# A change to a kernel

A Trainium2 kernel in raw Bass. Each change is traced through the code before it is run; then its result is given, and at the end why.

## The inputs

From the reference program:

~~~python
kernel_name = 'mk_xattn_seq_d4_seqx_r8_4fb54e'
~~~

The reference program's inputs, by name, type and shape:

~~~text
x: float32 [16, 128, 256]
ctx_2048: float32 [16, 128, 256]
mask_BxS2_ik0: int32 [16, 128]
mask_1x1xSxS2_fc1: float32 [1, 1, 128, 128]
mask_Bx1xSxS2_ff1: float32 [16, 1, 128, 128]
L0_xattn_Wq: float32 [16, 128]
L0_xattn_bq: float32 [16]
L0_xattn_Wk: float32 [16, 128]
L0_xattn_bk: float32 [16]
L0_xattn_Wv: float32 [128, 128]
L0_xattn_bv: float32 [128]
L1_xattn_q_w: float32 [256, 256]
L1_xattn_q_b: float32 [256]
L1_xattn_kv_w: float32 [256, 512]
L1_xattn_kv_b: float32 [512]
L1_xattn_out_w: float32 [256, 256]
L1_xattn_out_b: float32 [256]
L1_xattn_postnorm_w: float32 [256]
L1_xattn_mlp_w1: float32 [256, 1024]
L1_xattn_mlp_b1: float32 [1024]
L1_xattn_mlp_w2: float32 [1024, 256]
L1_xattn_mlp_b2: float32 [256]
L2_xattn_ln1_scale: float32 [256]
L2_xattn_ln1_offset: float32 [256]
L2_xattn_wq1: float32 [256, 2048]
L2_xattn_bq1: float32 [2048]
L2_xattn_wk1: float32 [256, 2048]
L2_xattn_bk1: float32 [2048]
L2_xattn_wv1: float32 [256, 2048]
L2_xattn_bv1: float32 [2048]
L2_xattn_wo1: float32 [2048, 256]
L2_xattn_bo1: float32 [256]
L2_xattn_bias_k1: float32 [1, 1, 16, 128]
L2_xattn_bias_v1: float32 [1, 1, 16, 128]
L2_xattn_ln2_scale: float32 [256]
L2_xattn_ln2_offset: float32 [256]
L2_xattn_wq2: float32 [256, 2048]
L2_xattn_bq2: float32 [2048]
L2_xattn_wk2: float32 [256, 2048]
L2_xattn_bk2: float32 [2048]
L2_xattn_wv2: float32 [256, 2048]
L2_xattn_bv2: float32 [2048]
L2_xattn_wo2: float32 [2048, 256]
L2_xattn_bo2: float32 [256]
L2_xattn_bias_k2: float32 [1, 1, 16, 128]
L2_xattn_bias_v2: float32 [1, 1, 16, 128]
L2_xattn_ln_mlp_scale: float32 [256]
L2_xattn_ln_mlp_offset: float32 [256]
L2_xattn_w_fc1: float32 [256, 1024]
L2_xattn_b_fc1: float32 [1024]
L2_xattn_w_fc2: float32 [1024, 256]
L2_xattn_b_fc2: float32 [256]
L3_xattn_ln1_s: float32 [256]
L3_xattn_ln1_b: float32 [256]
L3_xattn_w_qkv: float32 [256, 768]
L3_xattn_b_qkv: float32 [768]
L3_xattn_w_ao: float32 [256, 256]
L3_xattn_b_ao: float32 [256]
L3_xattn_ln2_s: float32 [256]
L3_xattn_ln2_b: float32 [256]
L3_xattn_w_q: float32 [256, 256]
L3_xattn_b_q: float32 [256]
L3_xattn_w_kv: float32 [256, 512]
L3_xattn_b_kv: float32 [512]
L3_xattn_w_co: float32 [256, 256]
L3_xattn_b_co: float32 [256]
L3_xattn_ln3_s: float32 [256]
L3_xattn_ln3_b: float32 [256]
L3_xattn_w1: float32 [256, 1024]
L3_xattn_b1: float32 [1024]
L3_xattn_w2: float32 [1024, 256]
L3_xattn_b2: float32 [256]
~~~

## The kernel

This version passes the check below. Parts that the changes do not touch are left out, as marked.

~~~python
from contextlib import ExitStack
import concourse.bass as bass
from concourse import mybir
F32 = mybir.dt.float32
F32R = mybir.dt.float32r
I32 = mybir.dt.int32
ALU = mybir.AluOpType
ACT = mybir.ActivationFunctionType
AX = mybir.AxisListType
P = 128
B, S, D = 16, 128, 256
DC = D // P
GB = 4
G = B // GB
T = GB * S
# ... lines 16 to 18 left out
QH = 4
H2, K2 = 16, 128
HG = 4
# ... lines 22 to 28 stand in the diff
L3_MLP3_SLACK, L3_MLP3_RATE = 4, 2.3
COLUMNS = {"L1_xattn_q_b": 2, "L1_kv_b_k": 2, "L1_kv_b_v": 2, "L1_xattn_postnorm_w": 2, "L1_xattn_mlp_b1": 8}
for _i in "12":
# ... lines 32 to 37 left out
class Slot:
    def __init__(self, t, full=None, empty=None):
        self.t, self.full, self.empty, self.after = t, full, empty, None
        self.taken, self.uses, self.fills, self.freed = False, 0, 0, None
class Use:
    def __init__(self, slot):
        self.slot, self.t, self.n, self.before, self.after = slot, slot.t, slot.uses, slot.freed, slot.after
class Ring:
    def __init__(self, slots):
        self.slots, self.n = list(slots), 0
    def full(self):
        return all(s.taken for s in self.slots)
    def spare(self):
        return not self.full()
    def take(self):
        assert not self.full(), "the ring is too short"
        while self.slots[self.n % len(self.slots)].taken:
            self.n += 1
        slot = self.slots[self.n % len(self.slots)]
        self.n += 1
        use = Use(slot)
        slot.taken, slot.uses = True, slot.uses + 1
        return use
# ... lines 61 to 69 left out
def run(stages):
    while True:
        try:
            next(stages)
        except StopIteration as end:
            return end.value
# ... lines 76 to 85 left out
        self.order, self.place, self.counts, self.sems, self.use, self.info = [], {}, {}, {}, {}, {}
    def emit(self, stage, *key, **info):
        n = self.counts.get(stage, 0)
        self.counts[stage] = n + 1
        assert (stage, *key) not in self.place, (stage, key)
        self.place[(stage, *key)] = n + 1
        self.order.append((stage, key))
        self.info[(stage, *key)] = info
    def sem(self, name):
        if name not in self.sems:
            self.sems[name] = self.ctx.enter_context(self.nc.semaphore(name.replace(".", "_").replace(":", "_")))
        return self.sems[name]
    def done(self, name, *key):
        stage = name.split(".")[1].split(":")[0]
        return self.sem(name), self.place[(stage, *key)]
    def event(self, ev):
        if ev is None:
            return None, 0
        if ev[0] == "full":
            u = self.use[ev[1:]]
            return u.slot.full, u.fill
        if ev[0] == "empty":
            u = self.use[ev[1:]]
            return u.slot.empty, u.n + 1
        if ev[0] == "dma":
            return self.sem(ev[1]), ev[2]
        return self.done(*ev)
# ... lines 113 to 117 left out
    def slot(self, ring, *key):
        self.use[key] = ring.take()
    def free(self, *key, by=None):
        slot = self.use[key].slot
        slot.taken, slot.freed = False, by
# ... lines 123 to 131 left out
    def wait_ge(self, sem, value):
        if value > 0 and self.made.get(sem.name, 0) < value:
            self.eng.wait_ge(sem, value)
            self.made[sem.name] = value
def f32(ap):
    return ap.bitcast(F32)
def matmul_split(e, out, st, mv, start, stop, check=True):
# ... lines 139 to 142 left out
PHASES = ("l0", "l1", "l2a", "l3")
class Kernel:
    def __init__(self, nc, ctx, a, out):
        self.nc, self.ctx, self.a, self.out = nc, ctx, a, out
# ... lines 147 to 153 stand in the diff
        return Ring([Slot(self.sb(f"{name}{i}", shape, dt, scope)) for i in range(n)])
    def banks(self, *ids):
        return Ring([self.bank_slots[i] for i in ids])
    def cols(self, name):
        at = 0
        for n, c in COLUMNS.items():
            if n == name:
                return self.columns[:, at:at + c]
            at += c
        raise KeyError(name)
# ... lines 164 to 166 left out
    def load_weight(self, name, src, engine, view=None):
        pl, w = self.pl, self.wts[name]
# ... lines 169 to 182 left out
    def norm(self, u, g, src, src_done, gain, shift, rms, eps, dst, after=None, split=True):
        pl = self.pl
        yield from pl.until(self.xn)
        pl.slot(self.xn, "xn", u)
        self.norms[u] = dict(split=split, g=g, src=src, src_done=src_done, gain=gain, shift=shift, rms=rms, eps=eps, dst=dst, st=self.st,
                             xn_stage=self.xn_stage, last=self.last_norm.get(id(self.st)))
        self.last_norm[id(self.st)] = u
        for half in range(2):
            pl.emit("norm_stats", u, half)
            yield
        pl.emit("norm_var", u)
        yield
        yield from self.pause()
        pl.emit("norm_rstd", u)
        yield
        yield from self.pause()
        stage = self.norms[u]["xn_stage"]
        yield
        yield from self.pause()
        for half in range(2):
            pl.emit(stage.split(".")[1], u, half)
            yield
        if after is not None:
            after()
        if split:
            yield from pl.until(self.ntmp)
            pl.slot(self.ntmp, "ntmp", u)
        yield
        yield from self.pause()
# ... lines 212 to 218 stand in the diff
                pl.emit("norm_split", u, c)
        pl.free("xn", u, by=("full", "norm_tr", u, DC - 1))
        if not split:
            yield from self.pause()
            return ("empty", "norm_tr", u, DC - 1)
        pl.free("ntmp", u, by=("dve.norm_split", u, DC - 1))
        yield
# ... lines 226 to 241 stand in the diff
            yield
    def bias_rows(self, key, g, bias, *events):
        self.pl.emit("x_bias", key, g=g, bias=bias, events=events)
# ... lines 245 to 250 left out
        return ("empty", kind, src, 1)
    def project_cols(self, p, w, off, src, src_done, bias, dst, dst_key):
        pl = self.pl
# ... lines 254 to 260 stand in the diff
    def project_rows(self, p, w, off, src, src_done, dst_key):
        pl = self.pl
        for h in range(2):
# ... lines 264 to 272 left out
        return dict(st=self.sb(name + "_st", [P, GB, 6], F32, scope), mv=self.sb(name + "_mv", [P, GB, 2], F32, scope),
                    rs=self.sb(name + "_rs", [P, 5, GB], F32, scope))
    def plan(self):
        nc, a, pl = self.nc, self.a, self.pl
# ... lines 277 to 287 left out
        self.bank_slots = [Slot(t, pl.sem(f"pe.bank_full:{i}"), pl.sem(f"any.bank_empty:{i}")) for i, t in enumerate(tiles)]
        self.four_slot = Slot(self.ps_four, pl.sem("pe.four_full"), pl.sem("any.four_empty"))
        self.high_slot = Slot(self.ps_high, pl.sem("pe.high_full"), pl.sem("any.high_empty"))
        pl.emit("const")
        for phase in (self.plan_l0_l1, self.plan_l2_attention, self.plan_l3):
            with ExitStack() as scope:
                phase(scope)
        for g in range(G):
            pl.emit("store", g, after=self.x_done[g])
    def plan_l0_l1(self, scope):
        pl, a = self.pl, self.a
# ... lines 299 to 310 stand in the diff
        with ExitStack() as raw_scope:
            for n, k, m in (("w2", FC, D), ("w1", DC, F)):
                self.mlp_raw["l1", n] = self.sb("l1_raw_" + n, [P, k, m], F32, raw_scope)
# ... lines 314 to 317 left out
        self.wts["l1_wq"] = dict(t=sb("l1_wq", [P, 2, DC, D], F32R))
# ... lines 319 to 324 left out
        self.barrier("l1")
        self.plan_l1(scope)
    def plan_l0(self, scope):
        pl, a = self.pl, self.a
# ... lines 329 to 333 left out
        scores, tr, acc, misc = self.banks(0, 1), self.banks(2, 3), self.banks(4, 5), self.banks(6, 7)
# ... lines 335 to 395 left out
    def plan_l1(self, scope):
        pl = self.pl
        self.phase, self.xn_stage = "l1", "act.norm_xa"
# ... lines 399 to 405 stand in the diff
        vv = [self.ring(f"l1_vv{i}", 1, [P, GB, 2, D], F32, scope) for i in range(2)]
        mask_i, keys = self.ring("l1_mask_i", 1, [P, GB, S], I32, scope), self.ring("l1_keys", 2, [P, GB, S], F32R, scope)
        self.mt, self.vv = [x.t for x in mt.slots], [x.slots[0].t for x in vv]
        four, high = Ring([self.four_slot]), Ring([self.high_slot])
        low = self.bank_slots[0:4]
        over = self.tr = self.misc = self.side = self.banks(0, 1, 2, 3)
        bk1, pw, b1 = (self.cols(n) for n in ("L1_kv_b_k", "L1_xattn_postnorm_w", "L1_xattn_mlp_b1"))
# ... lines 413 to 417 left out
        begun, ready, h_done = {}, {}, {}
        def begin(g):
            t = ("l1", g)
            yield from pl.until(xs)
            pl.slot(xs, "xs", t)
# ... lines 423 to 429 stand in the diff
            yield from pl.until(keys)
            pl.slot(mask_i, "mask_i", g)
            pl.slot(keys, "keys", g)
            pl.emit("l1_mask_load", g)
# ... lines 434 to 447 stand in the diff
            for i, (src, done) in enumerate(((("ctx", g), None), (("xs", t), begun[g]["xs_done"]))):
                yield from pl.until(vv[i])
# ... lines 450 to 460 left out
        def heads(n):
            g = n // GB
            pl.slot(qp, "qp", n)
            pl.slot(kp, "kp", n)
            pl.emit("l1_heads", n, **begun[g])
            if n % GB == GB - 1:
                pl.free("qT", ("l1", g), by=("pool.l1_heads", n))
        def maxima(n, j):
            g = n // GB
            if j == 0:
                pl.slot(mt, "mt", n)
            pl.bank((four, high)[j], "four", n, "max", j)
# ... lines 473 to 478 stand in the diff
                pl.free("kT", ("l1", g), by=("full", "four", n, "max", 1))
                pl.free("keys", g, by=("full", "four", n, "max", 1))
# ... lines 481 to 512 left out
        def end(g):
# ... lines 514 to 519 left out
            for h in range(2):
                yield from pl.until(self.side)
                pl.bank(self.side, "out32", t, h)
                pl.emit("out32", t, h, w=self.l1_out_w, over=("pool.l1_ao", g * GB + GB - 1))
                pl.free("out32", t, h)
# ... lines 525 to 541 stand in the diff
                                            for g in range(1, G)))
        due = 0.0
        def fill(n):
# ... lines 545 to 551 left out
        for n in range(B + 1):
# ... lines 553 to 559 left out
            fill(n)
            if n < B:
                maxima(n, 1)
# ... lines 563 to 568 stand in the diff
                over_v(n - 1, 0)
                over_v(n - 1, 1)
# ... lines 571 to 596 stand in the diff
        for i, (n, k, m) in enumerate((("w2", FC, D), ("w1", DC, F))):
            self.mlp_w[phase, n] = self.sb(f"{phase}_{n}", [P, 2, k, m], F32R, scope), before[2 + i]
    def mlp_weights(self, phase, landed, parts=(("w1", 0), ("w2", 0), ("w1", 1), ("w2", 1))):
# ... lines 600 to 602 left out
    def mlp_input(self, u, m, hs_done):
        pl = self.pl
        yield from pl.until(self.mhs)
        pl.slot(self.mhs, "mhs", m)
        for c in range(DC):
# ... lines 608 to 616 stand in the diff
                pl.bank(self.misc, "up3", m, k)
                pl.emit("up3", m, k)
            if k == FC - 1:
                pl.free("mhs", m, by=("full", "up3", m, k))
            if k == 2:
                for i in range(2):
                    yield from pl.until(self.side)
                    pl.bank(self.side, "side", m, i)
            if k >= 2:
                pl.emit("down3", m, k - 2)
                pl.free("hid3", m, k - 2, by=("pe.down3", m, k - 2))
                yield
            if k < FC:
                pl.slot(self.hid3, "hid3", m, k)
# ... lines 631 to 638 stand in the diff
        sb = lambda n, s, dt=F32: self.sb(n, s, dt, scope)
        shapes = {**{k: [P, 2, DC, HG * K2] for k in ("wq", "wk", "wv")}, "wo": [P, 2, HG, D]}
        second = {k: Slot(sb(f"l2_{k}1", s, F32R)) for k, s in shapes.items()}
# ... lines 642 to 652 left out
        self.xn = self.ntmp = self.staging = staging
        V = self.ring("l2_V", 2, [P, GB, HG * K2], F32, scope)
# ... lines 655 to 657 left out
        self.st = self.norm_tiles("l2a", scope)
        self.tr, acc, proj, score_ring = self.banks(2, 3), self.banks(4, 5), self.banks(6, 7), self.banks(0, 1)
# ... lines 660 to 662 left out
        wslots, h_done = {}, {}
# ... lines 664 to 789 left out
        self.xn = self.ntmp = Ring([Slot(spare.t[:, 2 * i:2 * i + 2, :].rearrange("p b n -> p (b n)")) for i in range(2)])
        for k in shapes:
            W[k].slots[0].freed = ("dve.mlp_w", "l1", "w2", 1)
        self.slack = L2_SLACK
# ... lines 794 to 797 left out
        self.slack = 0
        self.xn = self.ntmp = staging
        spare.freed = ("dve.norm_split", ("l2a", 0, 2), DC - 1)
        for slot in (*second.values(), *late):
# ... lines 802 to 823 left out
        pl, a = self.pl, self.a
        self.phase, self.xn_stage = "l3", "act.norm_xa"
        sb = lambda n, s, dt=F32: self.sb(n, s, dt, scope)
        cols = {n: self.cols("L3_xattn_" + n)
                for n in ("ln1_s", "ln1_b", "ln2_s", "ln2_b", "ln3_s", "ln3_b", "b_qkv", "b_q", "b_kv", "b1")}
# ... lines 829 to 836 left out
        self.work = self.xn = self.staging = self.ring("l3_work", 2, [P, GB * D], F32, scope)
# ... lines 838 to 840 left out
        self.st = self.norm_tiles("l3", scope)
        hsr = self.ring("l3_hs", 2, [P, DC * T], F32, scope)
        qp, kT = self.ring("l3_qp", 2, [P, DC, 2, GB, S], F32, scope), self.ring("l3_kT", 2, [P, DC, GB, 1, S], F32, scope)
# ... lines 844 to 847 left out
        four, over = Ring([self.four_slot]), self.banks(4, 5, 6, 7)
        self.tr = self.misc = self.side = self.banks(*range(8))
        begun, ready, h_done = {}, {}, {}
# ... lines 851 to 1009 left out
        sm, pt = self.ring("l3_sm", 2, [P, 16, S], F32, attention), self.ring("l3_pt", 2, [P, 4, 4 * S], F32, attention)
        MS = self.ring("l3_mask2_", 2, [P, 2, GB, S], F32, attention)
        for slot in (*sm.slots, *pt.slots, *MS.slots):
            slot.freed = last
        self.xn_stage = "act.norm_xa"
        pl.emit("four_taken", "l3", emptied=[(slot.empty, slot.uses) for slot in self.bank_slots[0:4]])
        self.tr = self.misc = self.side = over
        self.slack = L3_SLACK
# ... lines 1018 to 1051 left out
        self.xn_stage = "dve.norm_xn"
        pl.emit("four_given", "l3", emptied=[(self.four_slot.empty, self.four_slot.uses)])
        self.tr = self.misc = self.side = self.banks(*range(8))
        self.slack = L3_MLP3_SLACK
# ... lines 1056 to 1064 left out
        nm = self.norms[u]
# ... lines 1066 to 1075 left out
    def sync_program(self, e):
        pl, a, q = self.pl, self.a, Queue(e)
        sem, use = pl.sem, pl.use
# ... lines 1079 to 1120 left out
        def l2_w_load(k, at, hg):
            u, n = use["l2_staging", k, at, hg], str(at + 1)
            q.wait_ge(*pl.event(u.before))
            if k == "wo":
                src = a["L2_xattn_wo" + n][hg * HG * K2:(hg + 1) * HG * K2, :].rearrange("(c p) n -> p c n", p=P)
                dst = u.t[:].rearrange("p (c n) -> p c n", c=HG)
            else:
                src = a[f"L2_xattn_{k}{n}"].rearrange("(c p) n -> p c n", p=P)[:, :, hg * HG * K2:(hg + 1) * HG * K2]
                dst = u.t[:].rearrange("p (c n) -> p c n", c=DC)
# ... lines 1130 to 1153 left out
        stages = dict(const=const, l0_loads=l0_loads, l1_loads=l1_loads, load_group=load_group, w_kv_load=w_kv_load,
# ... lines 1155 to 1157 left out
                      phase=lambda name: self.phase_start(q, e, name))
# ... lines 1159 to 1161 left out
        q.wait_ge(sem("sp.store"), 16 * G)
        e.nop()
    def gpsimd_program(self, e):
        pl, q = self.pl, Queue(e)
        sem, use = pl.sem, pl.use
# ... lines 1167 to 1185 left out
            for t in (*self.mt, *self.vv):
                e.memset(t[:], 0.0).then_inc(sem("pool.l1_const"), 1)
        def l1_heads(n):
# ... lines 1189 to 1196 stand in the diff
            q.wait_ge(*pl.event(kp.before))
            for i in range(2):
                ins = e.tensor_scalar(kp.t[:, :, i, :].rearrange("p j (s t) -> p j s t", s=2), kT[:, :, b],
                                      self.parity[:, i:i + 1], self.spare_row[:, i:i + 1], ALU.mult, ALU.add)
            ins.then_inc(sem("pool.l1_heads"), 1)
        def l0_scores(b):
            pr, mx = use["prob", b].t, use["mx", b].t
            q.wait_ge(*pl.done("dve.l0_scores:r", b))
            e.tensor_tensor(pr[:], pr[:], mx[:, 2, :].unsqueeze(2).to_broadcast([P, 2, D]), ALU.mult).then_inc(
                sem("pool.l0_scores"), 1)
        def w_pool(name, c0):
            f = pl.info["w_pool", name, c0]
            t = self.wts[name]["t"]
            st = use["staging", name, c0].t[:, 0:f["m"] * f["n"]].rearrange("p (c n) -> p c n", c=f["m"])
            hi, lo = (t[:, s, c0:c0 + f["m"], :] for s in (0, 1))
            q.wait_ge(*pl.event(f["landed"]))
            e.tensor_scalar(hi, st, 1.0, 1.0, ALU.mult, ALU.mult).then_inc(sem("pool.w_pool:hi"), 1)
            q.wait_ge(*pl.done("pool.w_pool:hi", name, c0))
            e.tensor_tensor(lo, st, f32(hi), ALU.subtract).then_inc(sem("pool.w_pool"), 1)
        def w_kv(i):
            st = use["staging", "l1_wkv"].t[:].rearrange("p (c n s) -> p c n s", c=DC, s=2)[:, :, :, i]
            hi, lo = self.wkv[:, i, 0], self.wkv[:, i, 1]
            q.wait_ge(*pl.event(pl.info["w_kv_load",]["landed"]))
            e.tensor_scalar(hi, st, 1.0, 1.0, ALU.mult, ALU.mult).then_inc(sem("pool.w_kv:hi"), 1)
            q.wait_ge(*pl.done("pool.w_kv:hi", i))
            e.tensor_tensor(lo, st, f32(hi), ALU.subtract).then_inc(sem("pool.w_kv"), 1)
        def l2_w(k, at, hg, half):
# ... lines 1224 to 1226 left out
            st = u[:].rearrange("p (c n) -> p c n", c=c)[:, cs]
# ... lines 1228 to 1233 left out
        def norm_rstd(u):
            nm = self.norms[u]
# ... lines 1236 to 1254 left out
            e.tensor_tensor(x, x, f["bias"][:].unsqueeze(1).to_broadcast([P, GB, D]), ALU.add).then_inc(sem("pool.x_bias"), 1)
# ... lines 1256 to 1285 left out
        def l1_y0(g):
            ys, u = use["ys", g].t[:].rearrange("p (b d) -> p b d", b=GB), use["ys", g]
# ... lines 1288 to 1307 left out
        def l3_mask2(g):
            ms = use["mask2", g].t
            q.wait_ge(*pl.event(pl.info["l3_mask2_load", g]["landed"]))
            e.tensor_scalar(ms[:, 1], ms[:, 0], -1.0, 40000.0, ALU.add, ALU.mult).then_inc(sem("pool.l3_mask2"), 1)
        stages = dict(const=const, l0_scores=l0_scores, w_pool=w_pool, w_kv=w_kv, l2_w=l2_w, x_bias=x_bias, norm_rstd=norm_rstd, l3_const=l3_const, l3_scores=l3_scores, l1_ao=l1_ao, l3_ao=l3_ao, l1_const=l1_const,
                      l1_heads=l1_heads, l1_y0=l1_y0, l2_k=l2_k, l2_norm=l2_norm, l3_mask2=l3_mask2,
                      phase=lambda name: self.phase_start(q, e, name))
# ... lines 1315 to 1317 left out
    def scalar_program(self, e):
        pl, q = self.pl, Queue(e)
        sem, use = pl.sem, pl.use
# ... lines 1321 to 1323 left out
        def l0_project(b):
# ... lines 1325 to 1328 left out
            e.activation(qk.t[:, 1, :], bk.t[0:D0, D:2 * D], ACT.Identity, bias=self.bk0[:, 0:1]).then_inc(bk.slot.empty, 1)
# ... lines 1330 to 1332 left out
            q.wait_ge(*pl.done("dve.l0_project:v", b))
            e.activation(self.ctxT[:, 0, :, h], bv.t[:, 2 * P:4 * P].rearrange("p (c n) -> p c n", c=2), ACT.Copy).then_inc(
                sem("act.l0_project"), 1)
        def l0_scores(b):
            bk, pr, mx = use["l0_scores", b], use["prob", b], use["mx", b].t
            q.wait_ge(*pl.done("dve.l0_scores:m", b))
            q.wait_ge(*pl.event(pr.before))
            table(ACT.Exp)
            for c in range(2):
                ins = e.activation(pr.t[:, c, :], bk.t[:, c * D:(c + 1) * D], ACT.Exp, bias=mx[:, 0, c:c + 1],
# ... lines 1343 to 1348 stand in the diff
            e.activation(xs.t[:, 0, c, :], bk.t, ACT.Copy).then_inc(sem("act.l1_xT"), 1)
        def table(func):
            if func in (ACT.Exp, ACT.Ln) and self.table_set != "natural_log_exp_and_others":
# ... lines 1352 to 1355 left out
        def norm_xa(u, half):
            nm = self.norms[u]
            rs, xn = nm["st"]["rs"], use["xn", u]
            if half == 0:
                q.wait_ge(*pl.done("pool.norm_rstd", u))
                q.wait_ge(*pl.event(xn.before))
            for b in (2 * half, 2 * half + 1):
                ins = e.activation(xn.t[:].rearrange("p (b d) -> p b d", b=GB)[:, b, :], self.rows_of(u, b), ACT.Identity,
# ... lines 1364 to 1369 stand in the diff
            q.wait_ge(*pl.event(tmp.before))
            e.activation(tmp.t[:].rearrange("p (c t) -> p c t", c=DC)[:, c, :], bk.t, ACT.Identity,
                         scale=nm["gain"][:, c:c + 1], bias=nm["shift"][:, c:c + 1] if nm["shift"] is not None else 0.0
# ... lines 1373 to 1378 stand in the diff
            q.wait_ge(*pl.event(dst.before))
            e.activation(out, bk.t.rearrange("p (b t) -> p b t", b=GB), ACT.Identity, bias=f["bias"][:, j:j + 1]).then_inc(
                bk.slot.empty, 1)
        def l1_probs(n, s):
            bk, pt = use["four", n, "prob", s], use["pt", n, s]
            q.wait_ge(*pl.event(("full", "four", n, "prob", s)))
            q.wait_ge(*pl.event(pt.before))
# ... lines 1386 to 1391 left out
        def hid3(m, k):
# ... lines 1393 to 1397 left out
            e.activation(bk.t, bk.t, f["func"], bias=f["b1"][:, k:k + 1]).then_inc(sem("act.hid3"), 1)
        def l3_keys(kind, g, j):
            f, bk = pl.info["l3_keys", kind, g, j], use["cols", (kind, g, "keys"), j]
            dst = use[f["dst"]]
            q.wait_ge(*pl.event(("full", "cols", (kind, g, "keys"), j)))
            q.wait_ge(*pl.event(dst.before))
            e.activation(dst.t[:, j, :, 0, :], bk.t.rearrange("p (b t) -> p b t", b=GB), ACT.Identity,
                         bias=self.l3_cols["b_qkv"][:, 2 + j:3 + j]).then_inc(bk.slot.empty, 1)
        def l3_queries(kind, g, j):
            f, bk = pl.info["l3_queries", kind, g, j], use["cols", (kind, g, "queries"), j]
            dst = use[f["dst"]]
            q.wait_ge(sem("dve.l3_const:q"), 2)
            q.wait_ge(*pl.event(("full", "cols", (kind, g, "queries"), j)))
            q.wait_ge(*pl.event(dst.before))
# ... lines 1412 to 1415 left out
        def l3_probs(n):
            bk, pt = use["four", "l3", n, 1], use["pt", n]
# ... lines 1418 to 1493 left out
    def vector_program(self, e):
        pl, q = self.pl, Queue(e)
        sem, use = pl.sem, pl.use
# ... lines 1497 to 1548 left out
        def l0_loads():
            q.wait_ge(sem("sp.l0_small"), 96)
            e.tensor_scalar(self.ones[:], self.wvT[:], 0.0, 1.0, ALU.mult, ALU.add).then_inc(sem("dve.l0_loads"), 1)
        def l0_project(b):
# ... lines 1553 to 1556 left out
            e.tensor_copy(v.t[:].rearrange("p c n -> p (c n)"), bv.t[:, 0:2 * P]).then_inc(sem("dve.l0_project:v"), 1)
            hi, lo = self.ctxT[:, 0, :, h], self.ctxT[:, 1, :, h]
            q.wait_ge(*pl.done("act.l0_project", b))
            e.tensor_tensor(lo, bv.t[:, 2 * P:4 * P].rearrange("p (c n) -> p c n", c=2), f32(hi), ALU.subtract).then_inc(
                bv.slot.empty, 1)
        def l0_scores(b):
            bk, mx = use["l0_scores", b], use["mx", b]
            q.wait_ge(*pl.event(("full", "l0_scores", b)))
            q.wait_ge(*pl.event(mx.before))
            e.tensor_reduce(mx.t[:, 0, :], bk.t.rearrange("p (c n) -> p c n", c=2), AX.X, ALU.max, negate=True).then_inc(
                sem("dve.l0_scores:m"), 1)
            q.wait_ge(*pl.event(("empty", "l0_scores", b)))
            e.reciprocal(mx.t[:, 2, :], mx.t[:, 1, :]).then_inc(sem("dve.l0_scores:r"), 1)
        def l0_values(b):
            bk, pt = use["l0_tr", b], use["probT", b]
            q.wait_ge(*pl.event(("full", "l0_tr", b)))
            q.wait_ge(*pl.event(pt.before))
            e.tensor_copy(pt.t[:].rearrange("p m n -> p (m n)"), bk.t).then_inc(bk.slot.empty, 1)
        def l0_out(b):
            bk, x = use["l0_out", b], self.x_tok[:, b, :]
            q.wait_ge(*pl.event(("full", "l0_out", b)))
            e.scalar_tensor_tensor(out=x, in0=bk.t[:, 0:D], scalar=self.bv0[:, 0:1], in1=x, op0=ALU.add,
                                   op1=ALU.add).then_inc(bk.slot.empty, 1)
        def w_dve(name, c0):
            f = pl.info["w_dve", name, c0]
            t = self.wts[name]["t"]
            st = use["staging", name, c0].t[:, 0:f["m"] * f["n"]].rearrange("p (c n) -> p c n", c=f["m"])
            hi, lo = (t[:, s, c0:c0 + f["m"], :] for s in (0, 1))
            q.wait_ge(*pl.event(f["landed"]))
            e.tensor_copy(hi, st).then_inc(sem("dve.w_dve:hi"), 1)
# ... lines 1587 to 1595 stand in the diff
            q.wait_ge(*pl.event(ky.before))
            e.tensor_scalar(ky.t[:], mi[:], 0.0, NEG, ALU.is_equal, ALU.mult).then_inc(sem("dve.l1_key_mask"), 1)
        def out32(t, h):
# ... lines 1599 to 1603 left out
            q.wait_ge(*pl.event(("full", "out32", t, h)))
            e.tensor_tensor(y, y, bk.t.rearrange("p (b d) -> p b d", b=2), ALU.add).then_inc(bk.slot.empty, 1)
        def norm_stats(u, half):
            nm = self.norms[u]
            st = nm["st"]["st"]
            q.wait_ge(*pl.event(nm["src_done"]))
            if nm["src"] is not None:
                q.wait_ge(*pl.event(("empty", "out32", u, 0)))
# ... lines 1612 to 1614 left out
        def norm_var(u):
            nm = self.norms[u]
            st, mv, rs = (nm["st"][k] for k in ("st", "mv", "rs"))
# ... lines 1618 to 1621 left out
            if not nm["rms"]:
                self.rms += 1
                q.wait_ge(sem("dve.norm_rms"), self.rms)
                if nm["last"] is not None:
                    q.wait_ge(*pl.done("pool.norm_rstd", nm["last"]))
                if nm["xn_stage"] == "act.norm_xa":
                    e.tensor_scalar(rs[:, 1, :], mv[:, :, 0], -1.0, None, ALU.mult)
                e.tensor_scalar(rs[:, 3, :], mv[:, :, 1], nm["eps"], None, ALU.add).then_inc(sem("dve.norm_var"), 1)
# ... lines 1630 to 1639 left out
        def norm_xn(u, half):
            nm = self.norms[u]
            mv, rs = nm["st"]["mv"], nm["st"]["rs"]
            xn = use["xn", u]
# ... lines 1644 to 1646 left out
            for b in (2 * half, 2 * half + 1):
                dst = xn.t[:].rearrange("p (b d) -> p b d", b=GB)[:, b, :]
# ... lines 1649 to 1653 left out
        def norm_split(u, c):
            nm = self.norms[u]
            tmp = use["ntmp", u].t[:].rearrange("p (c t) -> p c t", c=DC)[:, c, :]
            dst = use[nm["dst"]]
# ... lines 1658 to 1768 left out
        def l2_tr(n):
            bk, pt = use["l2_tr", n], use["l2_probT", n]
            q.wait_ge(*pl.event(("full", "l2_tr", n)))
            q.wait_ge(*pl.event(pt.before))
            e.tensor_copy(pt.t[:], bk.t).then_inc(bk.slot.empty, 1)
        def l2_values(n):
# ... lines 1775 to 1777 left out
            e.scalar_tensor_tensor(out=ao[:, 1, :], in0=bk.t, scalar=self.cols(f"L2_xattn_bv{at + 1}")[:, hd:hd + 1],
                                   in1=f32(ao[:, 0, :]), op0=ALU.add, op1=ALU.subtract).then_inc(bk.slot.empty, 1)
        def l2_bw(at, hg):
            bk, n = use["l2_bw", at, hg], str(at + 1)
            if hg == 0:
                q.wait_ge(sem("sp.columns"), 16)
                e.tensor_tensor(self.dv[:], self.cols("L2_xattn_bias_v" + n), self.cols("L2_xattn_bv" + n),
                                ALU.subtract).then_inc(sem("dve.l2_bw:d"), 1)
                if at:
                    q.wait_ge(*pl.event(("full", "l2_bw", at - 1, H2 // HG - 1)))
                    q.wait_ge(*pl.done("pe.l2_out_bias", at - 1, G - 1))
                else:
                    e.tensor_scalar(self.dsel[:].rearrange("p i a c -> p i (a c)"), self.ident[:, 0:1].unsqueeze(2).to_broadcast(
                        [P, 2, H2 * H2]), 0.0, None, ALU.mult).then_inc(sem("dve.l2_bw:z"), 1)
# ... lines 1792 to 1796 left out
                e.tensor_tensor(lo, self.dv[:], f32(hi), ALU.subtract).then_inc(sem("dve.l2_bw:s"), 1)
            q.wait_ge(*pl.event(("full", "l2_bw", at, hg)))
            if hg == 0:
                e.tensor_copy(self.BW[:], bk.t[0:H2, 0:D]).then_inc(bk.slot.empty, 1)
            else:
                q.wait_ge(*pl.event(("empty", "l2_bw", at, hg - 1)))
# ... lines 1803 to 1809 stand in the diff
                      l2_v=l2_v, l2_scores=l2_scores, l2_norm=l2_norm, l2_tr=l2_tr,
                      l2_values=l2_values, l2_bw=l2_bw, phase=lambda name: self.phase_start(q, e, name))
        for stage, key in pl.order:
            if stage in stages:
                stages[stage](*key)
    def tensor_program(self, e):
        pl, q = self.pl, Queue(e)
        sem, use = pl.sem, pl.use
# ... lines 1818 to 1831 left out
        def l0_project(b):
# ... lines 1833 to 1846 left out
        def l0_scores(b):
# ... lines 1848 to 1853 left out
        def l0_values(b):
# ... lines 1855 to 1861 left out
        def l0_out(b):
            v, pt = use["v", b].t, use["probT", b].t
# ... lines 1864 to 1869 left out
        def l1_xT(g, c):
# ... lines 1871 to 1914 left out
        def l1_probs(n, s):
            kp, qa = use["kp", n].t, use["qa", n].t
# ... lines 1917 to 1924 left out
        def l1_over(n, j):
            f, b, t = pl.info["l1_over", n, j], n % GB, ("l1", n // GB)
            pt, vv = [use["pt", n, s].t for s in range(2)], [use["vv", t, s].t for s in range(2)]
            q.wait_ge(*pl.event(f["v_done"]))
            for s in range(2):
                q.wait_ge(*pl.event(("empty", "four", n, "prob", s)))
# ... lines 1931 to 1947 left out
        def out32(t, h):
            f, ao = pl.info["out32", t, h], use["ao", t].t
            wo = f["w"]
            q.wait_ge(*pl.event(f["over"]))
# ... lines 1952 to 1955 left out
                    ins = e.matmul(bk.t[:, b * D:(b + 1) * D], ao[:, j, 2 * h + b, :], wo[:, j, :], start=j == 0, stop=j == DC - 1)
            ins.then_inc(bk.slot.full, 1)
        def up3(m, k):
# ... lines 1959 to 1965 stand in the diff
                                   c == 0, c == DC - 1)
            ins.then_inc(bk.slot.full, 1)
        def down3(m, k):
            f, hid = self.mlps[m], [use["hid3", m, k].t[:, i, :] for i in range(2)]
            w = self.mlp_halves(f["phase"], "w2")
            q.wait_ge(*pl.done("dve.mlp_w", f["phase"], "w2", 2 * k // FC))
            q.wait_ge(*pl.event(("empty", "up3", m, k)))
            banks = [fill("side", m, i) for i in range(2)]
# ... lines 1974 to 1976 left out
            ins.then_inc(sem("pe.down3"), 1)
        def norm_tr(u, c):
            xn = use["xn", u].t[:].rearrange("p (b d) -> p b d", b=GB)
            q.wait_ge(*pl.done(self.norms[u]["xn_stage"], u, 1))
            bk = fill("norm_tr", u, c)
            for b in range(GB):
                ins = e.transpose(bk.t[:, b * S:(b + 1) * S], xn[:, b, c * P:(c + 1) * P], self.ident[:])
            ins.then_inc(bk.slot.full, 1)
        def cols(p, j):
            f = pl.info["cols", p, j]
            w, src = self.wts[f["w"]], self.halves(f["src"])
            q.wait_ge(*pl.event(w["done"]))
            q.wait_ge(*pl.event(f["src_done"]))
            bk = fill("cols", p, j)
            for c in range(DC):
                ins = matmul_split(e, bk.t, [w["t"][:, s, c, f["off"] + j * P:f["off"] + (j + 1) * P] for s in (0, 1)],
                                   [src[:, s, c, :] for s in (0, 1)], c == 0, c == DC - 1)
            ins.then_inc(bk.slot.full, 1)
        def rows(p, h, stage="rows"):
# ... lines 1996 to 1998 left out
            q.wait_ge(*pl.event(f["src_done"]))
# ... lines 2000 to 2013 left out
        def plain_cols(f, key):
            hs = use[f["hs"]].t[:].rearrange("p (c t) -> p c t", c=DC)
# ... lines 2016 to 2210 left out
~~~

## The check

Each version is built for the chip and then run in the instruction-level simulator with its race detector on. The run must end, and the outputs must be finite and agree with the reference within bounds. A version can fail by a data race, a semaphore race, a deadlock, NaN or inf, wrong values, a read of memory that it has not written, or a refusal by the build. The simulator fills memory that was never written with NaN and refuses most reads of bytes that still belong to an earlier tile. The race detector takes semaphore waits and drains, with what follows from them, as order. Queue order serves between TensorE's matmuls and transposes, except in the row-tile case below; on another engine it does not order a compute instruction's write after an earlier compute instruction's read, whatever the distance. It also counts as data races, when nothing orders them, two engines on one PSUM bank and 32-partition quadrant, reads included; two matmuls from different row tiles of one tiling mode into one bank and quadrant; and two Pool instructions in which different Q7 cores both read or both write the same 16 partitions, the cores being counted from each operand's start partition. A wait on an engine's compute instruction covers its earlier compute instructions. Most reads of SBUF or PSUM bytes last written under another tensor's name are refused, padding included.

## Change 1, to the kernel above

~~~diff
--- before.py
+++ after.py
@@ -22,7 +22,7 @@
 F = 1024
 FC = F // P
 NEG = -1.0e30
-L1_RATE, L1_SLACK = (0.7, 1.0, 1.0, 0.9), 1
+L1_RATE, L1_SLACK = (0.7, 0.85, 0.85, 0.85), 1
 L2_SLACK = 2
 L3_RATE, L3_SLACK = 2.1, 2
 L3_MLP2_SLACK, L3_MLP2_RATES = 12, (5.0, 9.5, 9.5)
@@ -147,7 +147,7 @@
         self.pl = Plan(nc, ctx)
         self.norms, self.mlps, self.outs, self.nas, self.wts = {}, {}, {}, {}, {}
         self.x_done, self.dma_n = [None] * G, {}
-        self.last_norm, self.slack, self.mlp_w, self.mlp_raw = {}, 0, {}, {}
+        self.last_norm, self.slack, self.evac, self.mlp_w, self.mlp_raw = {}, 0, "act", {}, {}
     def sb(self, name, shape, dt=F32, scope=None):
         return (scope or self.ctx).enter_context(self.nc.sbuf_tensor(name, shape, dt))
     def ring(self, name, n, shape, dt=F32, scope=None):
@@ -212,7 +212,7 @@
         for c in range(DC):
             yield from pl.until(self.tr)
             pl.bank(self.tr, "norm_tr", u, c)
-            pl.emit("norm_tr", u, c)
+            pl.emit("norm_tr", u, c, by=self.evac)
             pl.free("norm_tr", u, c)
             yield
             if split:
@@ -226,16 +226,16 @@
         return ("dve.norm_split", u, DC - 1)
     def within(self, stages, tr, work, st, xn_stage):
         while True:
-            here = self.tr, self.misc, self.side, self.work, self.xn, self.st, self.xn_stage
+            here = self.tr, self.misc, self.side, self.work, self.xn, self.ntmp, self.st, self.xn_stage
             self.tr = self.misc = self.side = tr
-            self.work = self.xn = work
+            self.work = self.xn = self.ntmp = work
             self.st, self.xn_stage = st, xn_stage
             try:
                 next(stages)
             except StopIteration:
                 return
             finally:
-                self.tr, self.misc, self.side, self.work, self.xn, self.st, self.xn_stage = here
+                self.tr, self.misc, self.side, self.work, self.xn, self.ntmp, self.st, self.xn_stage = here
             yield
     def pause(self):
         for _ in range(self.slack):
@@ -254,7 +254,7 @@
         for j in range(DC):
             yield from pl.until(self.misc)
             pl.bank(self.misc, "cols", p, j)
-            pl.emit("cols", p, j, w=w, off=off, src=src, src_done=src_done, bias=bias, dst=dst, dst_key=dst_key)
+            pl.emit("cols", p, j, w=w, off=off, src=src, src_done=src_done, bias=bias, dst=dst, dst_key=dst_key, by=self.evac)
             pl.free("cols", p, j)
             yield
         return ("empty", "cols", p, DC - 1)
@@ -299,12 +299,14 @@
         self.phase = "l01"
         sb = lambda n, s, dt=F32: self.sb(n, s, dt, scope)
         with ExitStack() as mlp_scope:
-            self.mlp_tiles("l1", mlp_scope, (("pool.l1_heads", B - 1), ("full", "four", B - 1, "prob", 1), ("full", "over", B - 1),
+            last_hs = Slot(self.sb("l1_hs3", [P, 2, DC, T], F32R, mlp_scope))
+            last_hs.freed = ("pool.l1_heads", B - 1)
+            self.mlp_tiles("l1", mlp_scope, (None, ("full", "four", B - 1, "prob", 1), ("full", "over", B - 1),
                                              ("full", "four", B - 1, "max", 1)))
         ring = lambda n, k, s: self.ring("l1_" + n, k, s, F32, scope)
-        self.l1_buf = dict(qT=ring("qT", 2, [P, DC, GB, S]), kp=ring("kp", 2, [P, DC, 2, 2 * S]), pt=ring("pt", 2, [P, 4, 4 * S]),
-                           kT=ring("kT", 2, [P, DC, GB, 2, S]), work=ring("work", 2, [P, GB * D]), hs=ring("hs", 4, [P, DC * T]))
-        self.l1_buf["hs"].slots.reverse()
+        self.l1_buf = dict(qT=ring("qT", 2, [P, DC, GB, S]), kp=ring("kp", 2, [P, DC, 2, 2 * S]), pt=ring("pt", 2, [P, 4, 4 * S]), kT=ring("kT", 2, [P, DC, GB, 2, S]),
+                           work=ring("work", 2, [P, GB * D]))
+        self.l1_buf["hs"] = Ring([*self.ring("l1_hs", 3, [P, 2, DC, T], F32R, scope).slots[::-1], last_hs])
         self.l1_st = self.norm_tiles("l1", scope)
         self.l1_ob, self.l1_b2, self.l1_out_w = sb("l1_ob", [P, D]), sb("l1_b2", [P, D]), sb("l1_out_w", [P, DC, D])
         self.l1_buf["ao"] = ring("ao", 2, [P, DC, GB, S])
@@ -399,7 +401,7 @@
         sb = lambda n, s, dt=F32: self.sb(n, s, dt, scope)
         self.st, self.slack = self.l1_st, L1_SLACK
         xs, qT, kT, kp, pt, hs, ao = (self.l1_buf[k] for k in ("xs", "qT", "kT", "kp", "pt", "hs", "ao"))
-        self.work = self.xn = self.l1_buf["work"]
+        self.work = self.xn = self.ntmp = self.l1_buf["work"]
         qp = self.ring("l1_qp", 2, [P, DC, 2, S], F32, scope)
         mt, qa = self.ring("l1_mt", 2, [P, 4 * S], F32, scope), self.ring("l1_qa", 2, [P, 4, S], F32, scope)
         rec = self.ring("l1_rec", 2, [P, 2 * S], F32, scope)
@@ -423,7 +425,7 @@
             for c in range(DC):
                 yield from pl.until(self.tr)
                 pl.bank(self.tr, "l1_xT", g, c)
-                pl.emit("l1_xT", g, c, x_done=self.x_done[g])
+                pl.emit("l1_xT", g, c, x_done=self.x_done[g], by=self.evac)
                 pl.free("l1_xT", g, c)
                 yield
             xs_done = ("empty", "l1_xT", g, DC - 1)
@@ -434,14 +436,14 @@
             yield from pl.until(kT)
             pl.slot(kT, "kT", t)
             for i, (src, done) in enumerate(((("ctx", g), None), (("xs", t), xs_done))):
-                k_done = yield from self.project_cols(("l1_k", g, i), "l1_wk", 0, src, done, bk1, i, ("kT", t))
+                yield from self.project_cols(("l1_k", g, i), "l1_wk", 0, src, done, bk1, i, ("kT", t))
             yield from pl.until(qT)
             pl.slot(qT, "qT", t)
-            q_done = yield from self.project_cols(("l1_q", g), "l1_wq", 0, ("xs", t), xs_done, self.cols("L1_xattn_q_b"),
-                                                  None, ("qT", t))
+            yield from self.project_cols(("l1_q", g), "l1_wq", 0, ("xs", t), xs_done, self.cols("L1_xattn_q_b"), None, ("qT", t))
             pl.emit("l1_key_mask", g)
             pl.free("mask_i", g, by=("dve.l1_key_mask", g))
-            begun[g] = dict(xs_done=xs_done, q_done=q_done, k_done=k_done)
+            begun[g] = dict(xs_done=xs_done, done=[("empty", "cols", p, j) for p in (("l1_k", g, 0), ("l1_k", g, 1), ("l1_q", g))
+                                                   for j in range(DC)])
             yield
         def values(g):
             t = ("l1", g)
@@ -473,6 +475,7 @@
             pl.emit("l1_max", n, j, emptied=[(slot.empty, slot.uses) for slot in low] if j == 0 else ())
             pl.free("four", n, "max", j)
             if j == 0:
+                over.n = 0
                 for i, slot in enumerate(low):
                     slot.after = (pl.sem("dve.l1_max:a"), n + 1) if i < 2 else (self.four_slot.empty, self.four_slot.uses)
             if j == 1 and n % GB == GB - 1:
@@ -525,17 +528,16 @@
                 yield
             pl.free("ao", t, by=("full", "out32", t, 1))
             yield from pl.until(hs)
-            pl.slot(hs, "hs", t)
+            pl.slot(hs, "mhs", t)
             def rows_done():
                 pl.free("ys", g, by=(self.norms[t]["xn_stage"], t, 1))
                 self.bias_rows(t, g, self.l1_b2, ("pool.l1_y0", g), ("full", "l1_xT", g, DC - 1))
-            h_done[g] = yield from self.norm(t, g, ("ys", g), ("empty", "out32", t, 1), pw, None, True, 1e-6, ("hs", t), rows_done,
-                                             split=False)
-        def mlp_in(g):
-            return self.mlp_input(("hs", ("l1", g)), ("l1", g), h_done[g])
+            h_done[g] = yield from self.norm(t, g, ("ys", g), ("empty", "out32", t, 1), pw, None, True, 1e-6, ("mhs", t), rows_done)
         def mlp(g):
             t = ("l1", g)
-            yield from self.mlp_split(t, "l1", b1, ACT.Gelu_apprx_tanh, (lambda: mlp_in(g + 1)) if g + 1 < G else None)
+            while g not in h_done:
+                yield
+            yield from self.mlp_split(t, "l1", b1, ACT.Gelu_apprx_tanh, h_done[g])
             self.x_done[g] = self.x_add(t, g, t, ("pool.x_bias", t))
         run(begin(0))
         rest = chain(values(0), begin(1), *(alternate(chain(values(g), begin(g + 1) if g + 1 < G else iter(())), end(g - 1))
@@ -563,6 +565,8 @@
             else:
                 next(weights)
                 next(weights)
+            if n + 1 < B and (n + 1) // GB in begun:
+                heads(n + 1)
             if n > 0:
                 while (n - 1) // GB not in ready:
                     next(rest)
@@ -571,26 +575,27 @@
             fill(n)
             if n < B:
                 run(shifted(n))
-            if n + 1 < B:
+            if n + 1 < B and ("l1_heads", n + 1) not in pl.place:
                 while (n + 1) // GB not in begun:
                     next(rest)
                 heads(n + 1)
             fill(n)
             if n < B:
                 probs(n, 0)
+            self.evac = "dve"
             fill(n)
+            self.evac = "act"
         run(rest)
         for slot in self.bank_slots[4:8]:
             slot.after = (self.high_slot.empty, self.high_slot.uses)
-        run(mlp_in(0))
-        self.l1_mlps = [self.within(mlp(g), self.banks(0, 1, 4, 5), self.work, self.st, "dve.norm_xn") for g in range(G)]
+        self.l1_mlps = [self.within(mlp(g), self.banks(0, 1, 3, 4, 5, 6), self.work, self.st, "dve.norm_xn") for g in range(G)]
         self.l1_last = self.within(chain(weights, last), self.banks(2, 3, 6, 7), self.work, self.st, "dve.norm_xn")
         while ("out32", ("l1", G - 1), 1) not in pl.place:
             next(self.l1_mlps[0])
             next(self.l1_last)
         self.barrier("l2a")
     def mlp_tiles(self, phase, scope, before):
-        self.mhs = self.ring(phase + "_mhs", 1, [P, 2, DC, T], F32R, scope)
+        self.mhs = self.ring(phase + "_mhs", 0 if phase == "l1" else 1, [P, 2, DC, T], F32R, scope)
         self.hid3 = self.ring(phase + "_hid", 2, [P, 2, T], F32R, scope)
         for slot in (*self.mhs.slots, *self.hid3.slots):
             slot.freed = before[0 if slot in self.mhs.slots else 1]
@@ -608,9 +613,9 @@
             pl.emit("mhs", m, c, src=u, src_done=hs_done)
             yield
         pl.free(*u, by=("dve.mhs", m, DC - 1))
-    def mlp_split(self, m, phase, b1, func, beside=None):
+    def mlp_split(self, m, phase, b1, func, in_done=None):
         pl = self.pl
-        self.mlps[m] = dict(phase=phase, b1=b1, func=func, down="pe.down3")
+        self.mlps[m] = dict(phase=phase, b1=b1, func=func, down="pe.down3", in_done=in_done or ("dve.mhs", m, DC - 1))
         for k in range(FC + 2):
             if k < FC:
                 yield from pl.until(self.misc)
@@ -631,8 +636,6 @@
                 pl.emit("hid3", m, k)
                 pl.free("up3", m, k)
                 yield
-            if k == FC and beside is not None:
-                yield from beside()
     def plan_l2_attention(self, scope):
         pl, a = self.pl, self.a
         self.phase, self.xn_stage = "l2a", "dve.norm_xn"
@@ -1189,8 +1192,8 @@
             f, b, t = pl.info["l1_heads", n], n % GB, ("l1", n // GB)
             qp, kp, qT, kT = use["qp", n], use["kp", n], use["qT", t].t, use["kT", t].t
             q.wait_ge(sem("dve.const"), 2)
-            q.wait_ge(*pl.event(f["q_done"]))
-            q.wait_ge(*pl.event(f["k_done"]))
+            for projected in f["done"]:
+                q.wait_ge(*pl.event(projected))
             q.wait_ge(*pl.event(qp.before))
             for i in range(2):
                 e.tensor_scalar(qp.t[:, :, i, :], qT[:, :, b, :], self.parity[:, i:i + 1], 0.0, ALU.mult, ALU.add)
@@ -1343,6 +1346,8 @@
                                    accum_out=mx[:, 1, c:c + 1])
             ins.then_inc(bk.slot.empty, 1)
         def l1_xT(g, c):
+            if pl.info["l1_xT", g, c]["by"] != "act":
+                return
             bk, xs = use["l1_xT", g, c], use["xs", ("l1", g)]
             q.wait_ge(*pl.event(("full", "l1_xT", g, c)))
             q.wait_ge(*pl.event(xs.before))
@@ -1364,6 +1369,8 @@
                                    scale=rs[:, 4, b:b + 1], bias=0.0 if nm["rms"] else rs[:, 0, b:b + 1])
             ins.then_inc(sem("act.norm_xa"), 1)
         def norm_tr(u, c):
+            if pl.info["norm_tr", u, c]["by"] != "act":
+                return
             nm, bk = self.norms[u], use["norm_tr", u, c]
             tmp = use["ntmp", u] if nm["split"] else use[nm["dst"]]
             q.wait_ge(*pl.event(("full", "norm_tr", u, c)))
@@ -1373,6 +1380,8 @@
                          ).then_inc(bk.slot.empty, 1)
         def cols(p, j):
             f, bk = pl.info["cols", p, j], use["cols", p, j]
+            if f["by"] != "act":
+                return
             dst = use[f["dst_key"]]
             out = dst.t[:, j] if f["dst"] is None else dst.t[:, j, :, f["dst"], :]
             q.wait_ge(*pl.event(("full", "cols", p, j)))
@@ -1587,9 +1596,33 @@
             q.wait_ge(*pl.done("dve.w_dve:hi", name, c0))
             e.tensor_tensor(lo, st, f32(hi), ALU.subtract).then_inc(sem("dve.w_dve"), 1)
         def l1_xT(g, c):
-            bk, xs = use["l1_xT", g, c], use["xs", ("l1", g)].t
-            q.wait_ge(*pl.done("act.l1_xT", g, c))
-            e.tensor_tensor(xs[:, 1, c, :], bk.t, f32(xs[:, 0, c, :]), ALU.subtract).then_inc(bk.slot.empty, 1)
+            bk, xs = use["l1_xT", g, c], use["xs", ("l1", g)]
+            if pl.info["l1_xT", g, c]["by"] == "act":
+                q.wait_ge(*pl.done("act.l1_xT", g, c))
+            else:
+                q.wait_ge(*pl.event(("full", "l1_xT", g, c)))
+                q.wait_ge(*pl.event(xs.before))
+                e.tensor_copy(xs.t[:, 0, c, :], bk.t).then_inc(sem("act.l1_xT"), 1)
+                q.wait_ge(*pl.done("act.l1_xT", g, c))
+            e.tensor_tensor(xs.t[:, 1, c, :], bk.t, f32(xs.t[:, 0, c, :]), ALU.subtract).then_inc(bk.slot.empty, 1)
+        def norm_tr(u, c):
+            if pl.info["norm_tr", u, c]["by"] != "dve":
+                return
+            nm, bk, tmp = self.norms[u], use["norm_tr", u, c], use["ntmp", u]
+            q.wait_ge(*pl.event(("full", "norm_tr", u, c)))
+            q.wait_ge(*pl.event(tmp.before))
+            e.tensor_scalar(tmp.t[:].rearrange("p (c t) -> p c t", c=DC)[:, c, :], bk.t, nm["gain"][:, c:c + 1], None,
+                            ALU.mult).then_inc(bk.slot.empty, 1)
+        def cols(p, j):
+            f, bk = pl.info["cols", p, j], use["cols", p, j]
+            if f["by"] != "dve":
+                return
+            dst = use[f["dst_key"]]
+            out = dst.t[:, j] if f["dst"] is None else dst.t[:, j, :, f["dst"], :]
+            q.wait_ge(*pl.event(("full", "cols", p, j)))
+            q.wait_ge(*pl.event(dst.before))
+            e.tensor_scalar(out, bk.t.rearrange("p (b t) -> p b t", b=GB), f["bias"][:, j:j + 1], None, ALU.add).then_inc(
+                bk.slot.empty, 1)
         def l1_key_mask(g):
             mi, ky = use["mask_i", g].t, use["keys", g]
             q.wait_ge(sem("sp.l1_mask"), 16 * pl.place["l1_mask_load", g])
@@ -1803,7 +1836,7 @@
                 e.tensor_tensor(self.BW[:], self.BW[:], bk.t[0:H2, 0:D], ALU.add).then_inc(bk.slot.empty, 1)
         self.rms = 0
         stages = dict(const=const, l1_const=l1_const, rows2=rows2, l1_max=l1_max, l1_shift=l1_shift,
-                      out32=out32, l0_loads=l0_loads, l0_project=l0_project, l0_scores=l0_scores, l0_values=l0_values, l0_out=l0_out, w_dve=w_dve,
+                      out32=out32, norm_tr=norm_tr, cols=cols, l0_loads=l0_loads, l0_project=l0_project, l0_scores=l0_scores, l0_values=l0_values, l0_out=l0_out, w_dve=w_dve,
                       l1_xT=l1_xT, l1_key_mask=l1_key_mask, norm_stats=norm_stats, norm_var=norm_var,
                       mlp_w=mlp_w, mhs=mhs, hid3=hid3, norm_xn=norm_xn, norm_split=norm_split, x_add=x_add, rows=rows,
                       l3_const=l3_const, l3_scores=l3_scores, l3_shift=l3_shift, l3_values=l3_values,
@@ -1959,7 +1992,7 @@
             f = self.mlps[m]
             w, hs = self.mlp_halves(f["phase"], "w1"), [use["mhs", m].t[:, i] for i in range(2)]
             q.wait_ge(*pl.done("dve.mlp_w", f["phase"], "w1", 2 * k // FC))
-            q.wait_ge(*pl.done("dve.mhs", m, DC - 1))
+            q.wait_ge(*pl.event(f["in_done"]))
             bk = fill("up3", m, k)
             for c in range(DC):
                 ins = matmul_split(e, bk.t, [half[:, c, k * P:(k + 1) * P] for half in w], [half[:, c, :] for half in hs],
~~~

### Trace

1. The diff, hunk by hunk.
- `L1_RATE` gets new pacing numbers.
- `self.evac = "act"` is new, and `by=self.evac` goes into the info of `norm_tr`, `cols` and `l1_xT`.
- `within` also swaps `self.ntmp`.
- `last_hs` [P,2,DC,T] F32R takes the first place in `mlp_scope`. The `hs` ring becomes three split tiles plus `last_hs`. The `l1` `mhs` ring has 0 slots.
- `begun` carries a `done` list of six column events.
- `over.n = 0` follows `maxima(n, 0)`.
- `end` norms with `split=True` into `("mhs", t)`, and the copy through `mlp_input` goes for L1.
- `heads(n + 1)` may come earlier. The last `fill` of each trip runs with `evac = "dve"`.
- The L1 MLP banks become 0,1,3,4,5,6.
- `mlp_split` takes `in_done`.
- ACT skips what DVE now does, and DVE gains `norm_tr`, `cols` and a copying branch in `l1_xT`.

2. Overlay of the MLP tiles. The first group has these sizes per partition: `last_hs` 2*2*512*4 = 8192, `hid3` 2*4096 = 8192, `w2` 2*8*256*4 = 16384, `w1` 16384. The second group laid over it is `qT` 2*4096 = 8192, `kp` 8192, `pt` 16384, `kT` 16384. The boundaries coincide. `last_hs` lies exactly on the two `qT` slots, and `last_hs.freed = ("pool.l1_heads", B - 1)` names the last Pool reader of `qT`. Those heads wait for every projection that wrote it. `mhs` held that place before, so no offset of `hid3`, `w2` or `w1` moves.

3. Which group gets `last_hs`? The slots are [hs2, hs1, hs0, last_hs], and no MLP runs before the main loop ends, so takes 0 to 3 serve g = 0..3 in order. g = 3 gets `last_hs`, with `before` = heads(15). The ring key is `"mhs"`, which `up3` reads as `use["mhs", m].t[:, i]` and `mlp_split` frees after `up3`. Shape and dtype match.

4. `in_done`. With split on, `norm` returns `("dve.norm_split", u, DC - 1)`, and `up3` waits on that through `pl.event`. The default keeps `("dve.mhs", m, DC - 1)` for other callers. `mlp` yields while `g not in h_done`, so the event exists when stored. Both halves are written by the split stage, whose body is left out.

5. Two slots of `work` for xn and ntmp. If `ys` also lives there, `ys` and `xn` fill the ring. Yet `after()` runs `rows_done`, which frees `ys` by the xn stage of half 1, before `pl.until(self.ntmp)`. The temporary's write waits `tmp.before`, so it follows the last read of `ys`. `xn` is released by the full event of the last transpose. No planning deadlock appears.

6. Semaphore `act.l1_xT` is now raised by two engines. Could ACT's increment for a later c come before DVE's for an earlier one?
- ACT for c = 0, DVE for c = 1: DVE first waits `done("act.l1_xT", g, 0)`, so its own increment is second.
- DVE for c = 0, ACT for c = 1: the switch back to ACT happens only after the last `fill` of trip n, and printed lines place the next `fill` in trip n+1. ACT waits for PE's full event. PE's bank is one of 0 to 3, and `slot.after` was set in `maxima(n + 1, 0)` to `dve.l1_max:a` or to `four_slot.empty`. Both are raised by DVE compute instructions after its earlier `l1_xT`, and a wait on an engine's compute instruction covers its earlier compute instructions. This needs maxima(n+1,0) to precede the first fill. The calls in lines 553 to 559 are left out, but `maxima(n, 1)` follows the first printed fill.

7. DVE's branch in itself. `tensor_copy` writes hi with an increment, then `q.wait_ge(*pl.done("act.l1_xT", g, c))` comes before the subtract. The Trainium skill warns that DVE's drain does not make a same-engine read-after-write safe; this wait does. The bank is released only by the subtract.

8. Empties raised by either engine. A bank's next fill waits for its previous empty, so increments of one bank semaphore are chained through PE. `cols` on DVE writes a disjoint `j` or `dst` part after `dst.before`. Two engines could finish out of order, so one last event would not be enough, but `for projected in f["done"]` waits for all six.

9. Operands. The DVE `norm_tr` leaves out the shift, and L1 passes `None` for it. Gain and bias are [P,1] fp32 columns, each instruction has one PSUM tensor input, and the output is in SBUF. These are legal forms. `evac` is back to "act" before `run(rest)`, so later phases keep ACT.

10. Early heads. `kp` has two slots, so heads(n+1) needs kp(n-1) free, meaning probs(n-1, 1) is already planned. `over_v(n - 1, 0)` consumes both prob halves right after the inserted lines, so that emission stands earlier, in the left-out lines. The place test prevents a second emission. All of Pool's new waits name things planned earlier, so no cycle forms.

11. Banks 3 and 6 are in both L1 tail rings, but the slots are shared objects and `take` skips a taken one. `over.n = 0` only alters rotation. L2's own `banks(2, 3)` and `banks(6, 7)` may find one slot held; whether every use there goes through `until` is left out.

12. Space and L2 overlay. `hs` goes from 16384 to 24576 bytes, 8192 more, and the total cannot be formed. L2 tiles reuse this memory while the L1 MLPs still run. The `second` tiles, 4*8192 = 32768, cover `last_hs`, `hid3` and `w2`, and get `freed` set after the tail. The three `hs` tiles now reach 81920 from the scope's base where they reached 73728, and `l1_st` and `l1_b2` shift with them. g = 0's tile is now read by `up3` itself, hence longer. What L2 places there is in left-out lines, so no collision can be shown.

13. Weighing. No printed line gives a fault. The riskiest new access is ACT's increment of `act.l1_xT` after a DVE one, closed by `slot.after = (pl.sem("dve.l1_max:a"), n + 1) if i < 2 else ...`. What remains is the unseen L2 layout over the longer `hs` region, which would show as a data race, or as a build refusal for space. The forecast is a pass.

Verdict before the run: it passes the check (chance of passing: 66 in 100).

### Result

The version passed the check. It also gave the right result on a Trainium2 chip.

## Why change 1 passed

A near version failed with a data race:

~~~text
RaceCondition: Single-core race (core 0)
READ(l1_qT0) without proper synchronization with prior op WRITE(l1_qT0) which is Activation instruction #167, but this READ is only synchronized with Activation instructions through #166.
Prior Instruction I-2127 : ACT Activation wait:S[pool_l1_heads]>=4 out=[dt.float32@l1_qT0_set:[[1024, 128], [1, 512]]] in=[dt.float32@ps_four_set+1536:[[2048, 128], [1, 512]], dt.float32@columns_set:[[228, 128], [1, 1]], 1, 0] func=ActivationFunctionType.Identity  update:S[any_bank_empty_3]++1
[cut]
~~~

From that version to this one:

~~~diff
--- before.py
+++ after.py
@@ -437,12 +437,12 @@
             pl.slot(kT, "kT", t)
             for i, (src, done) in enumerate(((("ctx", g), None), (("xs", t), xs_done))):
-                k_done = yield from self.project_cols(("l1_k", g, i), "l1_wk", 0, src, done, bk1, i, ("kT", t))
+                yield from self.project_cols(("l1_k", g, i), "l1_wk", 0, src, done, bk1, i, ("kT", t))
             yield from pl.until(qT)
             pl.slot(qT, "qT", t)
-            q_done = yield from self.project_cols(("l1_q", g), "l1_wq", 0, ("xs", t), xs_done, self.cols("L1_xattn_q_b"),
-                                                  None, ("qT", t))
+            yield from self.project_cols(("l1_q", g), "l1_wq", 0, ("xs", t), xs_done, self.cols("L1_xattn_q_b"), None, ("qT", t))
             pl.emit("l1_key_mask", g)
             pl.free("mask_i", g, by=("dve.l1_key_mask", g))
-            begun[g] = dict(xs_done=xs_done, q_done=q_done, k_done=k_done)
+            begun[g] = dict(xs_done=xs_done, done=[("empty", "cols", p, j) for p in (("l1_k", g, 0), ("l1_k", g, 1), ("l1_q", g))
+                                                   for j in range(DC)])
             yield
         def values(g):
@@ -1193,6 +1193,6 @@
             qp, kp, qT, kT = use["qp", n], use["kp", n], use["qT", t].t, use["kT", t].t
             q.wait_ge(sem("dve.const"), 2)
-            q.wait_ge(*pl.event(f["q_done"]))
-            q.wait_ge(*pl.event(f["k_done"]))
+            for projected in f["done"]:
+                q.wait_ge(*pl.event(projected))
             q.wait_ge(*pl.event(qp.before))
             for i in range(2):
~~~

With this change, the two column halves of one projection can be evacuated by different engines. `fill(n)` runs under `self.evac = "dve"` in one place and under `"act"` in the others. Each writer raises only its own bank's `empty`.

ScalarE and VectorE are independent engines, so j = 1 being finished on one does not by itself show that j = 0 is finished on the other. The readers in `l1_heads` are kept right by `for projected in f["done"]`, which waits for all six events: two `l1_k` projections and one `l1_q`, each with DC = 2.

The near version waited for `q_done` and `k_done`, and each of these is the `empty` of `DC - 1` alone. Its message shows the gap. The unordered write to `l1_qT0` starts at offset 0 and covers 512 elements, so it is j = 0. It is an Activation that waited for `pool_l1_heads` >= 4 and raised `any_bank_empty_3`, and the reader was ordered only through Activation #166. The wait value fits g = 2, the second use of that slot. The cut message names neither the reader nor the writer of j = 1. The repair changes only what `l1_heads` waits for, so the reader is the Pool `tensor_scalar` on `qT`. Had ScalarE written j = 1, the wait on its `empty` would have covered #167, so VectorE wrote it.

When ScalarE wrote both halves, a wait on the later one covered the earlier. The rule that a wait on an engine's compute instruction covers its earlier compute instructions comes from the check. The independence of engines comes from the Trainium skill's architecture page.

The trace in hindsight. Step 8 decided it: "one last event would not be enough", closed by the six waits, which is what the near version's race shows. Step 13 ranked the `act.l1_xT` increments as the riskiest access instead. 

Steps 6, 10, 11 and 12 rested partly on left-out lines: the place of `maxima(n + 1, 0)`, the engine behind `four_slot.empty`, the freeing of `kp`, L2's bank use and L2's layout. The result settles for this build that space suffices with the 8192 bytes more, and that the simulator found no race in the L2 reuse, the `act.l1_xT` order or the early heads. The correct chip run is separate evidence for the values only.

To carry over. When part of a stage's work moves to a second engine, check every wait that named only the last piece. Each reader needs the completion of every piece that a different engine may have written.
